# A change to a kernel

A Trainium2 kernel in raw Bass for eight cores. Each change is traced through the code before it is run; then its result is given, and at the end why.

## The inputs

The reference program's inputs, by name, type and shape, before any split over the cores:

~~~text
x: float32 [64, 64, 112, 112]
L0_conv_weight: float32 [64, 64]
L0_conv_bias: float32 [64]
L0_conv_offsets: int32 [64, 2]
L1_conv_weights: float32 [64, 8]
~~~

## The kernel

This version passes the check below.

~~~python
from contextlib import ExitStack
import concourse.bass as bass
from concourse import mybir
import numpy as np
CORES = 8
P = 128
C = 64
BATCH, H, W = 64, 112, 112
IMAGES = BATCH // CORES
HALVES = P // C
IMAGE = C * H * W
SHARE = IMAGES * IMAGE
NORM_GROUPS = 32
MEMBERS = P // NORM_GROUPS
PAD = 3
HALO = -(-(PAD * W + PAD) // 64) * 64
BANK = 512
PAIRS = IMAGES // 2
PLANE = H * W
PIECE = 4 * W
PIECES = PLANE // PIECE
GROUP_PIECES = 2
GROUP = GROUP_PIECES * PIECE
GROUPS = PLANE // GROUP
CHUNK_GROUPS = 2
CHUNK = CHUNK_GROUPS * GROUP
CHUNK_PIECES = CHUNK // PIECE
CHUNK_ROWS = CHUNK // W
CHUNKS = PLANE // CHUNK
SQUARES = CHUNKS + 1
PAIR_BUFS = 3
L0_SLOTS, L1_SLOTS = 2, 2
FIRST_SLOTS = L0_SLOTS + L1_SLOTS
LOW, HIGH = slice(0, C), slice(C, P)
DUOS_AFTER = [(0,) * 7, (0, 0, 1, 1, 1, 1, 1), (1,) * 7, (1,) * 7]
STATS_AFTER = [(0, 0, 0, 4, 0, 0, 4, 0, 4, 0, 4, 0, 4, 0), (1, 2, 2, 3, 2, 3, 3, 3, 3, 3, 3, 0, 0, 0),
               (0, 0, 1, 2, 2, 2, 3, 3, 3, 4, 4, 4, 0, 0), (0,) * 14]
STATS_END = [None] + [max(g for g in range(GROUPS) if pieces[g]) for pieces in STATS_AFTER[1:-1]] + [None]
GROUPS_BY_SCALAR = [(1, 3, 5, 7, 9, 11, 13), (1, 3, 7, 11), (3, 7, 11), ()]
GATHER_AFTER = [4, 5, 4, 4]
STORES_AHEAD = 2
EPS = 1e-5
SKIPPED = float(1 << 25)
assert PLANE % CHUNK == 0 and PIECE <= BANK and IMAGES * IMAGE + 2 * HALO < 1 << 24
assert all(sum(pieces) == PIECES for pieces in STATS_AFTER[1:-1])
assert CHUNK_GROUPS == 2 and sum(sum(duos) for duos in DUOS_AFTER) == (PAIRS - 1) * CHUNKS - 2
TAPS = 8
TAP_STRIDE = TAPS // 2
TAP_COLUMNS = P + (TAPS - 1) * HALVES
IDENTITY, SAME_GROUP, FIRST_TAP = 0, P, 2 * P
PARITY = FIRST_TAP + TAP_COLUMNS
ROW_LIMIT = PARITY + HALVES
SIGNS = ROW_LIMIT + HALVES
W0_ROW = SIGNS + MEMBERS - 1
W1_ROW = W0_ROW + C
BIAS = W1_ROW + TAPS
PARAMETERS = BIAS + 1
PLAIN_STATS, SWAPPED_STATS, PLAIN_MEAN, SWAPPED_MEAN, GROUP_BIAS = 0, 4, 8, 9, 10
def build(nc, x, offsets, parameters, out):
    f32, i32 = mybir.dt.float32, mybir.dt.int32
    ALU, ACT, AX = mybir.AluOpType, mybir.ActivationFunctionType, mybir.AxisListType.X
    x_pairs = x[HALO:HALO + SHARE].rearrange("(n p f) -> n p f", n=PAIRS, p=P)
    x_elements = x.rearrange("(n o) -> n o", o=1)
    out_pairs = out.rearrange("b c h w -> (b c h w)").rearrange("(n p f) -> n p f", n=PAIRS, p=P)
    channel_offsets = offsets.rearrange("(c h) d -> c h d", h=HALVES)[:, 0, :]
    channel_parameters = parameters.rearrange("(c h) d -> c h d", h=HALVES)[:, 0, :]
    with ExitStack() as ctx:
        def sb(name, shape, dt=f32):
            return ctx.enter_context(nc.sbuf_tensor(name, shape, dt))
        def sem(name):
            return ctx.enter_context(nc.semaphore(name))
        pairs = [sb(f"pairs{b}", [P, PLANE]) for b in range(PAIR_BUFS)]
        shifted = [sb(f"shifted{j}", [P, CHUNK]) for j in range(CHUNKS)]
        square_out = sb("square_out", [P, CHUNK], mybir.dt.bfloat16)
        params = sb("params", [P, PARAMETERS])
        identity = sb("identity", [P, C])
        group_mean = sb("group_mean", [P, C])
        group_share = sb("group_share", [P, C])
        w0_unmoved = sb("w0_unmoved", [P, C])
        w0_moved = sb("w0_moved", [P, C])
        w1_blocks = sb("w1_blocks", [P, C])
        w0_plain = sb("w0_plain", [P, 2, C])
        w0_swapped = sb("w0_swapped", [P, 2, C])
        w1_scaled = sb("w1_scaled", [P, 2, C])
        bias0 = sb("bias0", [P, 2, 1])
        bias_and_mean = sb("bias_and_mean", [P, 1])
        bias1 = sb("bias1", [P, 2, 2])
        shift_guess = sb("shift_guess", [P, 2, 1])
        group_bias = sb("group_bias", [P, 1])
        bn = sb("bn", [P, PIECES, 6])
        moments = sb("moments", [P, 3])
        x1_sums = sb("x1_sums", [P, 2, 2, GROUPS])
        x1_totals = sb("x1_totals", [P, 2])
        x_stats = sb("x_stats", [P, 2, 2, 3])
        x1_stats = sb("x1_stats", [P, 3])
        x_small = sb("x_small", [P, 6, 2])
        x1_small = sb("x1_small", [P, 6])
        offs = sb("offs", [P, 2], i32)
        offs_f = sb("offs_f", [P, 2])
        flat_shift = sb("flat_shift", [P, 1])
        unmoved = sb("unmoved", [P, 1])
        to_other = sb("to_other", [P, 1])
        gather_shift = sb("gather_shift", [P, 1])
        start = sb("start", [P, CHUNKS], i32)
        index = sb("index", [P, PAIRS, CHUNKS], i32)
        col_mask = sb("col_mask", [P, 2, PAD], i32)
        row_mask = sb("row_mask", [P, 2, PAD], i32)
        w1_diagonals = pairs[PAIR_BUFS - 1][:, 0:TAPS * C].rearrange("p (j c) -> p j c", j=TAPS)
        slots = [ctx.enter_context(nc.psum_tensor(f"slot{s}", [P, GROUP_PIECES, BANK], f32)) for s in range(L0_SLOTS)]
        l1_slots = [ctx.enter_context(nc.psum_tensor(f"l1_slot{s}", [P, GROUP_PIECES, BANK], f32))
                    for s in range(L1_SLOTS)]
        params_loaded, offsets_loaded = sem("params_loaded"), sem("offsets_loaded")
        matrices_ready, w1_spread, w1_placed = sem("matrices_ready"), sem("w1_spread"), sem("w1_placed")
        w1_taken = sem("w1_taken")
        starts_ready, index_ready, shifted_cleared = sem("starts_ready"), sem("index_ready"), sem("shifted_cleared")
        x_loaded = [[sem(f"x_loaded{b}_{j}") for j in range(CHUNKS)] for b in range(PAIR_BUFS)]
        stored = [[sem(f"stored{b}_{j}") for j in range(CHUNKS)] for b in range(PAIR_BUFS)]
        gathered = [sem(f"gathered{j}") for j in range(CHUNKS)]
        edges_fixed = sem("edges_fixed")
        x_summed, l0_filled, l1_filled = sem("x_summed"), sem("l0_filled"), sem("l1_filled")
        l0_added, l1_evacuated, l1_added = sem("l0_added"), sem("l1_evacuated"), sem("l1_added")
        l0_evacuated = sem("l0_evacuated")
        squares_summed = sem("squares_summed")
        moments_ready, plain_stats, stats_ready = sem("moments_ready"), sem("plain_stats"), sem("stats_ready")
        plain_mean = sem("plain_mean")
        variance_ready, root_ready = sem("variance_ready"), sem("root_ready")
        weights_ready, mean_ready, bias_ready = sem("weights_ready"), sem("mean_ready"), sem("bias_ready")
        dve_step = sem("dve_step")
        def column(at):
            return params[:, at:at + 1]
        bias_in = column(BIAS)
        def swapped(g):
            return g // CHUNK_GROUPS % 2 == 1 or g == GROUPS - 1
        def stores_of(j):
            return sum(1 + swapped(g) for g in {2 * j + (j == CHUNKS - 1), 2 * j})
        def pair(n):
            return pairs[n % PAIR_BUFS]
        def pair_uses(n):
            return n // PAIR_BUFS + 1
        def chunk_span(j):
            return slice(j * CHUNK, (j + 1) * CHUNK)
        def pieces_of(t, g):
            return t[:, g * GROUP:(g + 1) * GROUP].rearrange("p (b c) -> p b c", b=GROUP_PIECES)
        def shifted_pieces(g):
            return pieces_of(shifted[g // CHUNK_GROUPS], g % CHUNK_GROUPS)
        def slot_number(t):
            return t % FIRST_SLOTS if t < GROUPS else t % L0_SLOTS
        def slot_of(t):
            return (slots + l1_slots)[slot_number(t)][:, :, 0:PIECE]
        def by_scalar(t):
            return t % GROUPS in GROUPS_BY_SCALAR[t // GROUPS]
        def wait_l0_out(engine, t):
            scalars = sum(by_scalar(u) for u in range(t + 1))
            engine.wait_ge(l0_added, t + 1 - scalars)
            if scalars:
                engine.wait_ge(l0_evacuated, scalars)
        chains = [("x", 0)]
        for n in range(1, PAIRS):
            chains += [("x", n), ("x1", n - 1)]
        chains.append(("x1", PAIRS - 1))
        def x_chain(n):
            return chains.index(("x", n))
        def x1_chain(n):
            return chains.index(("x1", n))
        TOTAL = PAIRS * GROUPS
        duo_after, first = {}, 0
        for n in range(1, PAIRS):
            for i in range(CHUNKS):
                if DUOS_AFTER[n][i]:
                    duo_after[n, 2 * i] = first
                    first += 1
        leftover, last = range(first, TOTAL // 2 - CHUNKS), range(TOTAL // 2 - CHUNKS, TOTAL // 2)
        def duo_groups(d):
            n, i = divmod(d, CHUNKS)
            first_group = n * GROUPS + (4 * (i // 2) + i % 2 if i < CHUNKS - 1 else GROUPS - 2)
            return first_group, first_group + (2 if i < CHUNKS - 1 else 1)
        def x_turns(n):
            return [("stats", x_chain(n)), ("mean", x_chain(n))]
        turns = x_turns(0) + x_turns(1)
        for n in range(1, PAIRS):
            for g in range(GROUPS):
                if g == 2:
                    turns.append(("stats", x1_chain(n - 1)))
                if g == 4:
                    turns.append(("mean", x1_chain(n - 1)))
                if STATS_END[n] and g == STATS_END[n] + 2:
                    turns.append(("stats", x_chain(n + 1)))
                if (n, g) in duo_after:
                    turns += [("group", t) for t in duo_groups(duo_after[n, g])]
            if STATS_END[n]:
                turns.append(("mean", x_chain(n + 1)))
        for d in leftover:
            turns += [("group", t) for t in duo_groups(d)]
            if d == leftover[0]:
                turns.append(("stats", x1_chain(PAIRS - 1)))
        turns.append(("mean", x1_chain(PAIRS - 1)))
        in_l0_slots = {t: i % L0_SLOTS for i, t in enumerate(t for d in last[1::2] for t in duo_groups(d))}
        turns += [("group", t) for d in last[::2] for t in duo_groups(d)]
        l1_order = [t for kind, t in turns if kind == "group" and t // GROUPS < PAIRS - 1]
        l1_order += [t for d in last for t in duo_groups(d)]
        place = {t: q for q, t in enumerate(l1_order)}
        def taken_by_vector(t):
            at = [n for (n, g), d in duo_after.items() if t in duo_groups(d)]
            return swapped(t % GROUPS) and (t >= TOTAL - GROUPS or at == [PAIRS - 1])
        def wait_l1_out(engine, t):
            by_vector = taken_by_vector(t)
            count = sum(taken_by_vector(u) == by_vector for u in l1_order[:place[t] + 1])
            engine.wait_ge(l1_added if by_vector else l1_evacuated, count)
        def wait_turn(engine, turn):
            at = turns.index(turn)
            if at < L1_SLOTS:
                return
            if at < 2 * L1_SLOTS:
                wait_l0_out(engine, GROUPS - 1)
                return
            kind, number = turns[at - L1_SLOTS]
            if kind == "group":
                wait_l1_out(engine, number)
            else:
                engine.wait_ge(variance_ready if kind == "stats" else bias_ready, number + 1)
        def turn_slot(turn):
            return l1_slots[turns.index(turn) % L1_SLOTS]
        def l1_slot_of(t):
            return (slots[in_l0_slots[t]] if t in in_l0_slots else turn_slot(("group", t)))[:, :, 0:PIECE]
        def stats_bank(kind, number):
            return turn_slot((kind, number))[:, 0, :]
        def piece_of(n, g, k):
            return pieces_of(pair(n), g)[:, k, :]
        block = ctx.enter_context(nc.Block())
        @block.sync
        def _(sp):
            def load(n, j):
                if n >= PAIR_BUFS:
                    sp.wait_ge(stored[n % PAIR_BUFS][j], 16 * stores_of(j) * pair_uses(n - PAIR_BUFS))
                elif n == PAIR_BUFS - 1 and j == 0:
                    sp.wait_ge(w1_placed, 1)
                sp.dma_start(pair(n)[:, chunk_span(j)], x_pairs[n, :, chunk_span(j)]) \
                    .then_inc(x_loaded[n % PAIR_BUFS][j], 16)
            def store_groups(n, first, end, done):
                span = slice(first * GROUP, end * GROUP)
                if not swapped(first):
                    sp.dma_start(out_pairs[n, :, span], pair(n)[:, span]).then_inc(done, 16)
                else:
                    sp.dma_start(out_pairs[n, LOW, span], pair(n)[HIGH, span]).then_inc(done, 16)
                    sp.dma_start(out_pairs[n, HIGH, span], pair(n)[LOW, span]).then_inc(done, 16)
            def store(n, j):
                for t in (n * GROUPS + 2 * j, n * GROUPS + 2 * j + 1):
                    wait_l1_out(sp, t)
                done = stored[n % PAIR_BUFS][j]
                if swapped(2 * j) == swapped(2 * j + 1):
                    store_groups(n, 2 * j, 2 * j + 2, done)
                else:
                    for g in (2 * j, 2 * j + 1):
                        store_groups(n, g, g + 1, done)
            for rows in (LOW, HIGH):
                sp.dma_start(params[rows, :], channel_parameters).then_inc(params_loaded, 16)
            for n in range(PAIR_BUFS):
                if n > 0:
                    sp.wait_ge(gathered[0 if n == 1 else CHUNKS - 1], 16)
                for j in range(CHUNKS):
                    load(n, j)
            for n in range(PAIR_BUFS, PAIRS):
                for j in range(CHUNKS + STORES_AHEAD):
                    if j < CHUNKS:
                        store(n - PAIR_BUFS, j)
                    if j >= STORES_AHEAD:
                        load(n, j - STORES_AHEAD)
            for n in range(PAIRS - PAIR_BUFS, PAIRS):
                for j in range(CHUNKS):
                    store(n, j)
            for b in range(PAIR_BUFS):
                for j in range(CHUNKS):
                    sp.wait_ge(stored[b][j], 16 * stores_of(j) * len(range(b, PAIRS, PAIR_BUFS)))
        @block.gpsimd
        def _(pool):
            nc.gpsimd.iota(start[:], [[CHUNK, CHUNKS]], base=HALO, channel_multiplier=PLANE).then_inc(starts_ready, 1)
            for j in range(CHUNKS):
                nc.gpsimd.memset(shifted[j][:], 0.0).then_inc(shifted_cleared, 1)
            pool.wait_ge(matrices_ready, 1)
            for j in range(TAPS):
                nc.gpsimd.tensor_scalar(w1_diagonals[:, j, :], identity[:], column(W1_ROW + j), 1.0,
                                        ALU.mult, ALU.mult).then_inc(w1_spread, 1)
            pool.wait_ge(shifted_cleared, CHUNKS)
            for n in range(PAIRS):
                pool.wait_ge(index_ready, n + 1)
                pool.wait_ge(x_loaded[n % PAIR_BUFS][GATHER_AFTER[n]], 16 * pair_uses(n))
                for j in range(CHUNKS):
                    if n > 0:
                        pool.wait_ge(l0_filled, (n - 1) * GROUPS + (j + 1) * CHUNK_GROUPS)
                    nc.gpsimd.indirect_dma_start(
                        shifted[j][:], None, x_elements,
                        bass.IndirectOffsetOnAxis(ap=index[:, n, j:j + 1], axis=0),
                        bounds_check=SHARE + 2 * HALO - 1, oob_is_err=False).then_inc(gathered[j], 16)
        @block.scalar
        def _(act):
            squares = 0
            def square(n, first, end):
                nonlocal squares
                wait_l0_out(act, n * GROUPS + end - 1)
                if squares > 0:
                    act.wait_ge(squares_summed, squares)
                at = squares % SQUARES
                nc.scalar.activation(square_out[:, 0:(end - first) * GROUP], pair(n)[:, first * GROUP:end * GROUP],
                                     ACT.Square, bias=shift_guess[:, n % 2, :],
                                     accum_out=x1_sums[:, n % 2, 1, at:at + 1]).then_inc(squares_summed, 1)
                squares += 1
            def layer1(t):
                n, g = divmod(t, GROUPS)
                if g == 0:
                    act.wait_ge(bias_ready, x1_chain(n) + 1)
                act.wait_ge(l1_filled, place[t] + 1)
                side = int(swapped(g))
                nc.scalar.activation(pieces_of(pair(n), g), l1_slot_of(t), ACT.Identity,
                                     bias=bias1[:, n % 2, side:side + 1]).then_inc(l1_evacuated, 1)
            def layer0(t):
                n, g = divmod(t, GROUPS)
                act.wait_ge(bias_ready, x_chain(n) + 1)
                act.wait_ge(l0_filled, t + 1)
                nc.scalar.activation(pieces_of(pair(n), g), slot_of(t), ACT.Identity, bias=bias0[:, n % 2, :],
                                     accum_out=x1_sums[:, n % 2, 0, g:g + 1]).then_inc(l0_evacuated, 1)
            def duo(d):
                for t in duo_groups(d):
                    if not taken_by_vector(t):
                        layer1(t)
            def x_root(n):
                act.wait_ge(variance_ready, x_chain(n) + 1)
                nc.scalar.activation(x_small[:, 2, :], x_small[:, 1, :], ACT.Sqrt).then_inc(root_ready, 1)
            def x1_root(n):
                act.wait_ge(variance_ready, x1_chain(n) + 1)
                nc.scalar.activation(x1_small[:, 2:3], x1_small[:, 1:2], ACT.Sqrt).then_inc(root_ready, 1)
            for rows in (LOW, HIGH):
                act.dma_start(offs[rows, :], channel_offsets).then_inc(offsets_loaded, 16)
            act.wait_ge(w1_placed, 1)
            nc.scalar.activation(w1_blocks[:], slots[0][:, 0, 0:C], ACT.Identity).then_inc(w1_taken, 1)
            x_root(0)
            for n in range(PAIRS):
                for g in range(GROUPS):
                    if n == 0 and by_scalar(g):
                        layer0(g)
                    if g == 2 and n > 0:
                        x1_root(n - 1)
                    if STATS_END[n] and g == STATS_END[n] + 2:
                        x_root(n + 1)
                    if g == 0 and n > 1:
                        square(n - 1, GROUPS - 1, GROUPS)
                    elif g == GROUPS - 1:
                        square(n, g - 1, g)
                    elif g > 0 and g % CHUNK_GROUPS == 0:
                        square(n, g - CHUNK_GROUPS, g)
                    at, side = g - g % 2, g % 2
                    if (n, at) in duo_after:
                        t = duo_groups(duo_after[n, at])[side]
                        if not taken_by_vector(t):
                            layer1(t)
                    if n > 0 and by_scalar(n * GROUPS + g):
                        layer0(n * GROUPS + g)
                if n == 0:
                    square(0, GROUPS - 1, GROUPS)
                    x_root(1)
            square(PAIRS - 1, GROUPS - 1, GROUPS)
            for d in leftover:
                if d == leftover[-1]:
                    x1_root(PAIRS - 1)
                duo(d)
            for d in last:
                duo(d)
        @block.vector
        def _(dve):
            steps = 0
            def then(ins):
                nonlocal steps
                steps += 1
                ins.then_inc(dve_step, 1)
                dve.wait_ge(dve_step, steps)
            V = nc.vector
            V.memset(to_other[LOW, :], float(C * PLANE))
            V.memset(to_other[HIGH, :], -float(C * PLANE))
            V.memset(x1_sums[:, :, 1, SQUARES:], 0.0)
            dve.wait_ge(offsets_loaded, 32)
            then(V.tensor_copy(offs_f[:], offs[:]))
            then(V.scalar_tensor_tensor(flat_shift[:], offs_f[:, 0:1], float(W), offs_f[:, 1:2], ALU.mult, ALU.add))
            then(V.tensor_scalar(unmoved[:], flat_shift[:], 0.0, None, ALU.is_equal))
            then(V.scalar_tensor_tensor(gather_shift[:], unmoved[:], SKIPPED, flat_shift[:], ALU.mult, ALU.add))
            then(V.tensor_tensor(gather_shift[:], gather_shift[:], to_other[:], ALU.add))
            dve.wait_ge(starts_ready, 1)
            for n in range(PAIRS):
                V.tensor_scalar(index[:, n, :], start[:], gather_shift[:], float(n * HALVES * IMAGE),
                                ALU.add, ALU.add).then_inc(index_ready, 1)
            dve.wait_ge(params_loaded, 32)
            V.tensor_scalar(identity[:], params[:, IDENTITY:IDENTITY + P:HALVES], 1.0, None, ALU.mult)
            V.tensor_scalar(group_mean[:], params[:, SAME_GROUP:SAME_GROUP + P:HALVES], 1 / HALVES, None, ALU.mult)
            V.tensor_scalar(group_share[:], params[:, SAME_GROUP:SAME_GROUP + P:HALVES], 1 / (HALVES * PLANE), None,
                            ALU.mult).then_inc(matrices_ready, 1)
            for side in range(2):
                for k in range(PAD):
                    past, op = ((0.0, ALU.is_lt), (float(PAD - 1), ALU.is_gt))[side]
                    V.tensor_scalar(row_mask[:, side, k:k + 1], offs_f[:, 0:1], float(k), past, ALU.add, op)
                    V.tensor_scalar(col_mask[:, side, k:k + 1], offs_f[:, 1:2], float(k), past, ALU.add, op)
            w0_rows = params[:, W0_ROW:W0_ROW + C]
            then(V.tensor_scalar(w0_unmoved[:], w0_rows, unmoved[:], None, ALU.mult))
            then(V.tensor_tensor(w0_moved[:], w0_rows, w0_unmoved[:], ALU.subtract))
            def piece_stats(n, k):
                if k % CHUNK_PIECES == 0:
                    dve.wait_ge(x_loaded[n % PAIR_BUFS][k // CHUNK_PIECES], 16 * pair_uses(n))
                return V.bn_stats(bn[:, k, :], pair(n)[:, k * PIECE:(k + 1) * PIECE])
            def x_moments():
                then(V.bn_aggr(moments[:, 0:2], bn[:].rearrange("p k s -> p (k s)")))
                V.tensor_scalar(moments[:, 2:3], column(SIGNS), moments[:, 0:1], None, ALU.mult) \
                    .then_inc(moments_ready, 1)
            def next_pieces(n, first, end):
                for k in range(first, end):
                    ins = piece_stats(n, k)
                    if k == PIECES - 1:
                        then(ins)
                        x_moments()
            def x_variance(n):
                stats = x_stats[:, n % 2, :, :]
                dve.wait_ge(stats_ready, x_chain(n) + 1)
                bank = stats_bank("stats", x_chain(n))
                V.tensor_copy(stats[:, 0, :], bank[:, PLAIN_STATS:PLAIN_STATS + 3])
                then(V.tensor_copy(stats[:, 1, :], bank[:, SWAPPED_STATS:SWAPPED_STATS + 3]))
                V.scalar_tensor_tensor(shift_guess[:, n % 2, :], stats[:, 0, 0:1], -1.0, group_bias[:],
                                       ALU.mult, ALU.subtract)
                V.tensor_tensor(bias_and_mean[:], bias_in, stats[:, 0, 0:1], ALU.add)
                then(V.tensor_tensor(x_small[:, 0, :], stats[:, :, 2], stats[:, :, 2], ALU.mult))
                V.scalar_tensor_tensor(x_small[:, 1, :], x_small[:, 0, :], EPS, stats[:, :, 1], ALU.add, ALU.add) \
                    .then_inc(variance_ready, 1)
            def x_weights(n):
                s = x_small
                dve.wait_ge(root_ready, x_chain(n) + 1)
                then(V.reciprocal(s[:, 0, :], s[:, 2, :]))
                then(V.tensor_tensor(s[:, 3, :], s[:, 0, :], s[:, 1, :], ALU.mult))
                then(V.scalar_tensor_tensor(s[:, 4, :], s[:, 3, :], -0.5, s[:, 0, :], ALU.mult, ALU.mult))
                then(V.scalar_tensor_tensor(s[:, 5, :], s[:, 4, :], 1.5, s[:, 0, :], ALU.add, ALU.mult))
                V.scalar_tensor_tensor(w0_plain[:, n % 2, :], w0_unmoved[:], s[:, 5, 0:1], identity[:],
                                       ALU.mult, ALU.add)
                V.tensor_scalar(w0_swapped[:, n % 2, :], w0_moved[:], s[:, 5, 1:2], None, ALU.mult) \
                    .then_inc(weights_ready, 1)
            def x_bias(n):
                dve.wait_ge(mean_ready, x_chain(n) + 1)
                bank = stats_bank("mean", x_chain(n))
                V.tensor_tensor(bias0[:, n % 2, :], bias_and_mean[:], bank[:, PLAIN_MEAN:PLAIN_MEAN + 1],
                                ALU.subtract).then_inc(bias_ready, 1)
                dve.wait_ge(bias_ready, x_chain(n) + 1)
            def x1_moments(n):
                dve.wait_ge(squares_summed, (n + 1) * SQUARES)
                V.reduce_sum(x1_totals[:], x1_sums[:, n % 2, :, :], AX).then_inc(moments_ready, 1)
            def x1_variance(n):
                s = x1_small
                dve.wait_ge(stats_ready, x1_chain(n) + 1)
                bank = stats_bank("stats", x1_chain(n))
                V.tensor_copy(x1_stats[:, 2:3], bank[:, SWAPPED_STATS:SWAPPED_STATS + 1])
                then(V.tensor_copy(x1_stats[:, 0:2], bank[:, PLAIN_STATS:PLAIN_STATS + 2]))
                then(V.tensor_tensor(s[:, 0:1], x1_stats[:, 0:1], shift_guess[:, n % 2, :], ALU.add))
                then(V.scalar_tensor_tensor(s[:, 4:5], s[:, 0:1], s[:, 0:1], x1_stats[:, 1:2],
                                            ALU.mult, ALU.subtract))
                V.tensor_scalar(s[:, 1:2], s[:, 4:5], -1.0, EPS, ALU.mult, ALU.add).then_inc(variance_ready, 1)
            def x1_weights(n):
                s = x1_small
                dve.wait_ge(root_ready, x1_chain(n) + 1)
                then(V.reciprocal(s[:, 0:1], s[:, 2:3]))
                then(V.scalar_tensor_tensor(s[:, 3:4], s[:, 0:1], s[:, 1:2], s[:, 0:1], ALU.mult, ALU.mult))
                then(V.tensor_scalar(s[:, 4:5], s[:, 3:4], -0.5, 1.5, ALU.mult, ALU.add))
                then(V.tensor_tensor(s[:, 5:6], s[:, 0:1], s[:, 4:5], ALU.mult))
                V.scalar_tensor_tensor(w1_scaled[:, n % 2, :], w1_blocks[:], s[:, 5:6], identity[:],
                                       ALU.mult, ALU.add).then_inc(weights_ready, 1)
            def x1_bias(n):
                dve.wait_ge(mean_ready, x1_chain(n) + 1)
                bank = stats_bank("mean", x1_chain(n))
                V.tensor_tensor(bias1[:, n % 2, 0:1], x1_stats[:, 0:1], bank[:, PLAIN_MEAN:PLAIN_MEAN + 1],
                                ALU.subtract)
                V.tensor_tensor(bias1[:, n % 2, 1:2], x1_stats[:, 2:3], bank[:, SWAPPED_MEAN:SWAPPED_MEAN + 1],
                                ALU.subtract).then_inc(bias_ready, 1)
            def edge(n, j):
                dve.wait_ge(gathered[j], 16 * (n + 1))
                mean = x_stats[:, n % 2, 1, 0:1].unsqueeze(2)
                for side, at in ((0, 0), (1, CHUNKS - 1)):
                    if j == at:
                        first = side * (CHUNK - PAD * W)
                        outer = shifted[j][:, first:first + PAD * W].rearrange("p (h w) -> p h w", w=W)
                        then(V.copy_predicated(outer, row_mask[:, side, :].unsqueeze(2).to_broadcast([P, PAD, W]),
                                               mean.to_broadcast([P, PAD, W])))
                columns = bass.AP(tensor=shifted[j], offset=0,
                                  ap=[[CHUNK, P], [W, CHUNK_ROWS], [W - PAD, 2], [1, PAD]])
                V.copy_predicated(
                    columns, col_mask[:].unsqueeze(1).to_broadcast([P, CHUNK_ROWS, 2, PAD]),
                    mean.unsqueeze(3).to_broadcast([P, CHUNK_ROWS, 2, PAD])).then_inc(edges_fixed, 1)
            def layer0(n, g):
                t = n * GROUPS + g
                dve.wait_ge(l0_filled, t + 1)
                V.tensor_scalar(pieces_of(pair(n), g), slot_of(t), bias0[:, n % 2, :], None,
                                ALU.add, ALU.add, accum_out=x1_sums[:, n % 2, 0, g:g + 1]).then_inc(l0_added, 1)
            def swapped_group(t):
                n, g = divmod(t, GROUPS)
                dve.wait_ge(l1_filled, place[t] + 1)
                V.tensor_scalar(pieces_of(pair(n), g), l1_slot_of(t), bias1[:, n % 2, 1:2], None,
                                ALU.add).then_inc(l1_added, 1)
            for k in range(PIECES):
                ins = piece_stats(0, k)
            then(ins)
            x_moments()
            dve.wait_ge(stats_ready, 1)
            then(V.tensor_copy(group_bias[:], stats_bank("stats", 0)[:, GROUP_BIAS:GROUP_BIAS + 1]))
            x_variance(0)
            x_weights(0)
            edge(0, 0)
            x_bias(0)
            edge(0, 1)
            for n in range(PAIRS):
                has_next = n + 1 < PAIRS
                taken = 0
                for g in range(GROUPS):
                    if g % 2 == 1 and (n, g - 1) in duo_after:
                        t = duo_groups(duo_after[n, g - 1])[1]
                        if taken_by_vector(t):
                            dve.wait_ge(bias_ready, x1_chain(t // GROUPS) + 1)
                            swapped_group(t)
                    if not by_scalar(n * GROUPS + g):
                        layer0(n, g)
                    if g % CHUNK_GROUPS == 0 and 2 <= g // CHUNK_GROUPS + 2 < CHUNKS:
                        edge(n, g // CHUNK_GROUPS + 2)
                    if n > 0:
                        if g == 0:
                            x1_moments(n - 1)
                        if g == 1:
                            x1_variance(n - 1)
                        if g == 2:
                            x1_weights(n - 1)
                        if g == 3:
                            x1_bias(n - 1)
                    if has_next:
                        next_pieces(n + 1, taken, taken + STATS_AFTER[n][g])
                        taken += STATS_AFTER[n][g]
                        if STATS_END[n]:
                            if g == STATS_END[n] + 1:
                                x_variance(n + 1)
                            if g == STATS_END[n] + 2:
                                x_weights(n + 1)
                                edge(n + 1, 0)
                if n == 0:
                    next_pieces(1, taken, PIECES)
                    x_variance(1)
                    dve.wait_ge(w1_taken, 1)
                    x_weights(1)
                    edge(1, 0)
                if has_next:
                    x_bias(n + 1)
                    edge(n + 1, 1)
            x1_moments(PAIRS - 1)
            x1_variance(PAIRS - 1)
            x1_weights(PAIRS - 1)
            x1_bias(PAIRS - 1)
            dve.wait_ge(bias_ready, x1_chain(PAIRS - 1) + 1)
            for d in last:
                swapped_group(duo_groups(d)[1])
        @block.tensor
        def _(pe):
            beside = None
            def from_shifted(t, k):
                n, g = divmod(t, GROUPS)
                if k == 0:
                    if g % CHUNK_GROUPS == 0:
                        pe.wait_ge(edges_fixed, n * CHUNKS + g // CHUNK_GROUPS + 1)
                    pe.wait_ge(x_summed, t + 1)
                into, weight = slot_of(t)[:, k, :], w0_swapped[:, n % 2, :]
                piece = shifted_pieces(g)[:, k, :]
                nc.tensor.matmul(into[HIGH, :], weight[LOW, :], piece[LOW, :], start=False, stop=True)
                ins = nc.tensor.matmul(into[LOW, :], weight[HIGH, :], piece[HIGH, :], start=False, stop=True)
                if k == GROUP_PIECES - 1:
                    ins.then_inc(l0_filled, 1)
            def layer1(t, k):
                n, g = divmod(t, GROUPS)
                if g == 0 and k == 0:
                    pe.wait_ge(weights_ready, x1_chain(n) + 1)
                if k == 0:
                    if t not in in_l0_slots:
                        wait_turn(pe, ("group", t))
                    elif place[t] - 2 * L1_SLOTS in [place[u] for u in in_l0_slots]:
                        wait_l1_out(pe, l1_order[place[t] - 2 * L1_SLOTS])
                    else:
                        wait_l0_out(pe, TOTAL - 1)
                into, weight, piece = l1_slot_of(t)[:, k, :], w1_scaled[:, n % 2, :], piece_of(n, g, k)
                to_low, to_high = (HIGH, LOW) if swapped(g) else (LOW, HIGH)
                nc.tensor.matmul(into[to_low, :], weight[LOW, :], piece[LOW, :], start=True, stop=True)
                ins = nc.tensor.matmul(into[to_high, :], weight[HIGH, :], piece[HIGH, :], start=True, stop=True)
                if k == GROUP_PIECES - 1:
                    ins.then_inc(l1_filled, 1)
            def in_swapped_tiles(k):
                if beside is not None:
                    work, t = beside
                    work(t, k)
            def layer0(n, g):
                nonlocal beside
                t = n * GROUPS + g
                if g == 0:
                    pe.wait_ge(weights_ready, x_chain(n) + 1)
                if t == FIRST_SLOTS - 1:
                    pe.wait_ge(bias_ready, 1)
                used_by = [u for u in range(t) if slot_number(u) == slot_number(t)]
                if used_by:
                    wait_l0_out(pe, used_by[-1])
                weight = w0_plain[:, n % 2, :]
                for k in range(GROUP_PIECES):
                    into, piece = slot_of(t)[:, k, :], piece_of(n, g, k)
                    nc.tensor.matmul(into[LOW, :], weight[LOW, :], piece[LOW, :], start=True, stop=False)
                    ins = nc.tensor.matmul(into[HIGH, :], weight[HIGH, :], piece[HIGH, :], start=True, stop=False)
                    if k == GROUP_PIECES - 1:
                        ins.then_inc(x_summed, 1)
                    in_swapped_tiles(k)
                beside = from_shifted, t
            def duo_behind(d):
                nonlocal beside
                for k in range(GROUP_PIECES):
                    layer1(duo_groups(d)[0], k)
                    in_swapped_tiles(k)
                beside = layer1, duo_groups(d)[1]
            def duo(d):
                for k in range(GROUP_PIECES):
                    for t in duo_groups(d):
                        layer1(t, k)
            def finish_group():
                nonlocal beside
                for k in range(GROUP_PIECES):
                    in_swapped_tiles(k)
                beside = None
            def x_group_stats(n):
                number = x_chain(n)
                pe.wait_ge(moments_ready, number + 1)
                wait_turn(pe, ("stats", number))
                bank = stats_bank("stats", number)
                for rows in (LOW, HIGH):
                    ins = nc.tensor.matmul(bank[rows, PLAIN_STATS:PLAIN_STATS + 3], group_mean[rows, :],
                                           moments[rows, :], start=True, stop=True)
                ins.then_inc(plain_stats, 1)
                pe.wait_ge(plain_stats, number + 1)
                for rows, others in ((LOW, HIGH), (HIGH, LOW)):
                    ins = nc.tensor.matmul(bank[others, SWAPPED_STATS:SWAPPED_STATS + 3], group_mean[rows, :],
                                           moments[rows, :], start=True, stop=True)
                ins.then_inc(stats_ready, 1)
            def x1_group_stats(n):
                number = x1_chain(n)
                pe.wait_ge(moments_ready, number + 1)
                wait_turn(pe, ("stats", number))
                bank = stats_bank("stats", number)
                for rows in (LOW, HIGH):
                    ins = nc.tensor.matmul(bank[rows, PLAIN_STATS:PLAIN_STATS + 2], group_share[rows, :],
                                           x1_totals[rows, :], start=True, stop=True)
                ins.then_inc(plain_stats, 1)
                pe.wait_ge(plain_stats, number + 1)
                for rows, others in ((LOW, HIGH), (HIGH, LOW)):
                    ins = nc.tensor.matmul(bank[others, SWAPPED_STATS:SWAPPED_STATS + 1], group_share[rows, :],
                                           x1_totals[rows, 0:1], start=True, stop=True)
                ins.then_inc(stats_ready, 1)
            def x_mean_product(n):
                number = x_chain(n)
                pe.wait_ge(weights_ready, number + 1)
                wait_turn(pe, ("mean", number))
                bank = stats_bank("mean", number)
                mean = x_stats[:, n % 2, :, 0]
                at = slice(PLAIN_MEAN, PLAIN_MEAN + 1)
                for rows in (LOW, HIGH):
                    ins = nc.tensor.matmul(bank[rows, at], w0_plain[rows, n % 2, :], mean[rows, 0:1],
                                           start=True, stop=False)
                ins.then_inc(plain_mean, 1)
                pe.wait_ge(plain_mean, number + 1)
                for rows, others in ((LOW, HIGH), (HIGH, LOW)):
                    ins = nc.tensor.matmul(bank[others, at], w0_swapped[rows, n % 2, :], mean[rows, 1:2],
                                           start=False, stop=True)
                ins.then_inc(mean_ready, 1)
            def x1_mean_product(n):
                number = x1_chain(n)
                pe.wait_ge(weights_ready, number + 1)
                wait_turn(pe, ("mean", number))
                bank = stats_bank("mean", number)
                for rows in (LOW, HIGH):
                    ins = nc.tensor.matmul(bank[rows, PLAIN_MEAN:PLAIN_MEAN + 1], w1_scaled[rows, n % 2, :],
                                           x1_stats[rows, 0:1], start=True, stop=True)
                ins.then_inc(plain_mean, 1)
                pe.wait_ge(plain_mean, number + 1)
                for rows, others in ((LOW, HIGH), (HIGH, LOW)):
                    ins = nc.tensor.matmul(bank[others, SWAPPED_MEAN:SWAPPED_MEAN + 1], w1_scaled[rows, n % 2, :],
                                           x1_stats[rows, 0:1], start=True, stop=True)
                ins.then_inc(mean_ready, 1)
            pe.wait_ge(matrices_ready, 1)
            pe.wait_ge(params_loaded, 32)
            for rows in (LOW, HIGH):
                nc.tensor.matmul(stats_bank("stats", 0)[rows, GROUP_BIAS:GROUP_BIAS + 1], group_mean[rows, :], bias_in[rows, :],
                                 start=True, stop=True)
            pe.wait_ge(w1_spread, TAPS)
            for j in range(TAPS):
                at = FIRST_TAP + (TAPS - 1 - j) * HALVES
                for rows in (LOW, HIGH):
                    ins = nc.tensor.matmul(slots[0][rows, 0, 0:C], params[rows, at:at + P:HALVES], w1_diagonals[rows, j, :],
                                           start=j == 0, stop=j == TAPS - 1)
            ins.then_inc(w1_placed, 1)
            x_group_stats(0)
            x_mean_product(0)
            pe.wait_ge(w1_taken, 1)
            for n in range(PAIRS):
                for g in range(GROUPS):
                    layer0(n, g)
                    if n > 0:
                        if g == 2:
                            x1_group_stats(n - 1)
                        if g == 4:
                            x1_mean_product(n - 1)
                    if STATS_END[n] and g == STATS_END[n] + 2:
                        x_group_stats(n + 1)
                    if (n, g) in duo_after:
                        duo_behind(duo_after[n, g])
                    elif n > 0 and g % 2 == 0:
                        finish_group()
                finish_group()
                if n == 0:
                    x_group_stats(1)
                if n + 1 < PAIRS:
                    x_mean_product(n + 1)
            for d in leftover:
                duo(d)
                if d == leftover[0]:
                    x1_group_stats(PAIRS - 1)
            x1_mean_product(PAIRS - 1)
            for d in last:
                duo(d)
def _constants():
    partition = np.arange(P)
    half, member = partition % HALVES, partition % MEMBERS
    same_group = np.kron(np.eye(NORM_GROUPS), np.ones((MEMBERS, MEMBERS)))
    first_tap = (partition // HALVES * TAP_STRIDE * HALVES + half)[:, None]
    taps = (np.arange(TAP_COLUMNS)[None, :] - (TAPS - 1) * HALVES - first_tap) % P == 0
    parity = np.stack([half == 0, half == 1], axis=1)
    far = 4 * H
    limits = np.stack([np.where(half == 0, 0, -far), np.where(half == 1, PAD - 1, far)], axis=1)
    signs = np.array([[1, 1, -1, -1], [1, -1, 1, -1], [1, -1, -1, 1]])[:, member].T
    return np.concatenate([np.eye(P), same_group, taps, parity, limits, signs], axis=1).astype(np.float32)
def kernel(**inputs):
    import concourse.bacc as bacc
    from concourse.bass_utils import run_bass_kernel_spmd
    nc = bacc.Bacc("TRN2", target_bir_lowering=False, num_devices=CORES)
    w0, w1, b0, offsets = (np.repeat(np.asarray(inputs[name]), HALVES, axis=0) for name in
                           ("L0_conv_weight", "L1_conv_weights", "L0_conv_bias", "L0_conv_offsets"))
    shared = {"in_offsets": offsets,
              "in_parameters": np.concatenate([_constants(), w0, w1, b0[:, None]], axis=1)}
    x = np.ascontiguousarray(inputs["x"]).reshape(-1)
    around = np.zeros(HALO, x.dtype)
    x = np.concatenate([around, x, around])
    per_core = [{"in_x": x[c * SHARE:(c + 1) * SHARE + 2 * HALO], **shared}
                for c in range(CORES)]
    args = [nc.dram_tensor(name, a.shape, mybir.dt.from_np(a.dtype), kind="ExternalInput").ap()
            for name, a in per_core[0].items()]
    out = nc.dram_tensor("out", (IMAGES, C, H, W), mybir.dt.float32, kind="ExternalOutput").ap()
    build(nc, *args, out)
    results = run_bass_kernel_spmd(nc, per_core, core_ids=list(range(CORES))).results
    return np.concatenate([r["out"] for r in results])
~~~

## The check

Each version is built for the chip and then run in the instruction-level simulator with its race detector on. The run must end, and the outputs must be finite and agree with the reference within bounds. A version can fail by a data race, a semaphore race, a deadlock, NaN or inf, wrong values, a read of memory that it has not written, or a refusal by the build. The simulator fills memory that was never written with NaN and refuses most reads of bytes that still belong to an earlier tile.

## Change 1, to the kernel above

~~~diff
--- before.py
+++ after.py
@@ -103,8 +103,12 @@
         gather_shift = sb("gather_shift", [P, 1])
         start = sb("start", [P, CHUNKS], i32)
         index = sb("index", [P, PAIRS, CHUNKS], i32)
-        col_mask = sb("col_mask", [P, 2, PAD], i32)
-        row_mask = sb("row_mask", [P, 2, PAD], i32)
+        col_mask = sb("col_mask", [P, 2, PAD])
+        row_mask = sb("row_mask", [P, 2, PAD])
+        col_kept = sb("col_kept", [P, 2, PAD])
+        row_kept = sb("row_kept", [P, 2, PAD])
+        col_mean = sb("col_mean", [P, 2, PAD])
+        row_mean = sb("row_mean", [P, 2, PAD])
         w1_diagonals = pairs[PAIR_BUFS - 1][:, 0:TAPS * C].rearrange("p (j c) -> p j c", j=TAPS)
         slots = [ctx.enter_context(nc.psum_tensor(f"slot{s}", [P, GROUP_PIECES, BANK], f32)) for s in range(L0_SLOTS)]
         l1_slots = [ctx.enter_context(nc.psum_tensor(f"l1_slot{s}", [P, GROUP_PIECES, BANK], f32))
@@ -116,7 +120,7 @@
         x_loaded = [[sem(f"x_loaded{b}_{j}") for j in range(CHUNKS)] for b in range(PAIR_BUFS)]
         stored = [[sem(f"stored{b}_{j}") for j in range(CHUNKS)] for b in range(PAIR_BUFS)]
         gathered = [sem(f"gathered{j}") for j in range(CHUNKS)]
-        edges_fixed = sem("edges_fixed")
+        masks_ready, pool_step, edges_fixed = sem("masks_ready"), sem("pool_step"), sem("edges_fixed")
         x_summed, l0_filled, l1_filled = sem("x_summed"), sem("l0_filled"), sem("l1_filled")
         l0_added, l1_evacuated, l1_added = sem("l0_added"), sem("l1_evacuated"), sem("l1_added")
         l0_evacuated = sem("l0_evacuated")
@@ -281,16 +285,57 @@
                 nc.gpsimd.tensor_scalar(w1_diagonals[:, j, :], identity[:], column(W1_ROW + j), 1.0,
                                         ALU.mult, ALU.mult).then_inc(w1_spread, 1)
             pool.wait_ge(shifted_cleared, CHUNKS)
+            pool.wait_ge(masks_ready, 1)
+            steps = 0
+            def then(ins):
+                nonlocal steps
+                steps += 1
+                ins.then_inc(pool_step, 1)
+                pool.wait_ge(pool_step, steps)
+            def gather(n, j):
+                nc.gpsimd.indirect_dma_start(
+                    shifted[j][:], None, x_elements, bass.IndirectOffsetOnAxis(ap=index[:, n, j:j + 1], axis=0),
+                    bounds_check=SHARE + 2 * HALO - 1, oob_is_err=False).then_inc(gathered[j], 16)
+            def edge_means(n):
+                pool.wait_ge(weights_ready, x_chain(n) + 1)
+                mean = x_stats[:, n % 2, 1, 0:1]
+                nc.gpsimd.tensor_scalar(row_mean[:], row_mask[:], mean, 1.0, ALU.mult, ALU.mult)
+                then(nc.gpsimd.tensor_scalar(col_mean[:], col_mask[:], mean, 1.0, ALU.mult, ALU.mult))
+            def edge(n, j):
+                pool.wait_ge(gathered[j], 16 * (n + 1))
+                for side, at in ((0, 0), (1, CHUNKS - 1)):
+                    if j == at:
+                        first = side * (CHUNK - PAD * W)
+                        outer = shifted[j][:, first:first + PAD * W].rearrange("p (h w) -> p h w", w=W)
+                        kept, mean = (t[:, side, :].unsqueeze(2).to_broadcast([P, PAD, W]) for t in (row_kept, row_mean))
+                        then(nc.gpsimd.tensor_tensor(outer, outer, kept, ALU.mult))
+                        then(nc.gpsimd.tensor_tensor(outer, outer, mean, ALU.add))
+                columns = bass.AP(tensor=shifted[j], offset=0,
+                                  ap=[[CHUNK, P], [W, CHUNK_ROWS], [W - PAD, 2], [1, PAD]])
+                kept, mean = (t[:].unsqueeze(1).to_broadcast([P, CHUNK_ROWS, 2, PAD]) for t in (col_kept, col_mean))
+                then(nc.gpsimd.tensor_tensor(columns, columns, kept, ALU.mult))
+                nc.gpsimd.tensor_tensor(columns, columns, mean, ALU.add).then_inc(edges_fixed, 1)
+            pool.wait_ge(index_ready, 1)
+            pool.wait_ge(x_loaded[0][GATHER_AFTER[0]], 16)
+            for j in range(CHUNKS):
+                gather(0, j)
+            edge_means(0)
+            for j in range(2):
+                edge(0, j)
             for n in range(PAIRS):
-                pool.wait_ge(index_ready, n + 1)
-                pool.wait_ge(x_loaded[n % PAIR_BUFS][GATHER_AFTER[n]], 16 * pair_uses(n))
                 for j in range(CHUNKS):
-                    if n > 0:
-                        pool.wait_ge(l0_filled, (n - 1) * GROUPS + (j + 1) * CHUNK_GROUPS)
-                    nc.gpsimd.indirect_dma_start(
-                        shifted[j][:], None, x_elements,
-                        bass.IndirectOffsetOnAxis(ap=index[:, n, j:j + 1], axis=0),
-                        bounds_check=SHARE + 2 * HALO - 1, oob_is_err=False).then_inc(gathered[j], 16)
+                    if j + 2 < CHUNKS:
+                        edge(n, j + 2)
+                    if n + 1 < PAIRS:
+                        if j == 0:
+                            pool.wait_ge(index_ready, n + 2)
+                            pool.wait_ge(x_loaded[(n + 1) % PAIR_BUFS][GATHER_AFTER[n + 1]], 16 * pair_uses(n + 1))
+                        pool.wait_ge(l0_filled, n * GROUPS + (j + 1) * CHUNK_GROUPS)
+                        gather(n + 1, j)
+                if n + 1 < PAIRS:
+                    edge_means(n + 1)
+                    for j in range(2):
+                        edge(n + 1, j)
         @block.scalar
         def _(act):
             squares = 0
@@ -395,7 +440,10 @@
                 for k in range(PAD):
                     past, op = ((0.0, ALU.is_lt), (float(PAD - 1), ALU.is_gt))[side]
                     V.tensor_scalar(row_mask[:, side, k:k + 1], offs_f[:, 0:1], float(k), past, ALU.add, op)
-                    V.tensor_scalar(col_mask[:, side, k:k + 1], offs_f[:, 1:2], float(k), past, ALU.add, op)
+                    ins = V.tensor_scalar(col_mask[:, side, k:k + 1], offs_f[:, 1:2], float(k), past, ALU.add, op)
+            then(ins)
+            V.tensor_scalar(row_kept[:], row_mask[:], -1.0, 1.0, ALU.mult, ALU.add)
+            V.tensor_scalar(col_kept[:], col_mask[:], -1.0, 1.0, ALU.mult, ALU.add).then_inc(masks_ready, 1)
             w0_rows = params[:, W0_ROW:W0_ROW + C]
             then(V.tensor_scalar(w0_unmoved[:], w0_rows, unmoved[:], None, ALU.mult))
             then(V.tensor_tensor(w0_moved[:], w0_rows, w0_unmoved[:], ALU.subtract))
@@ -471,20 +519,6 @@
                                 ALU.subtract)
                 V.tensor_tensor(bias1[:, n % 2, 1:2], x1_stats[:, 2:3], bank[:, SWAPPED_MEAN:SWAPPED_MEAN + 1],
                                 ALU.subtract).then_inc(bias_ready, 1)
-            def edge(n, j):
-                dve.wait_ge(gathered[j], 16 * (n + 1))
-                mean = x_stats[:, n % 2, 1, 0:1].unsqueeze(2)
-                for side, at in ((0, 0), (1, CHUNKS - 1)):
-                    if j == at:
-                        first = side * (CHUNK - PAD * W)
-                        outer = shifted[j][:, first:first + PAD * W].rearrange("p (h w) -> p h w", w=W)
-                        then(V.copy_predicated(outer, row_mask[:, side, :].unsqueeze(2).to_broadcast([P, PAD, W]),
-                                               mean.to_broadcast([P, PAD, W])))
-                columns = bass.AP(tensor=shifted[j], offset=0,
-                                  ap=[[CHUNK, P], [W, CHUNK_ROWS], [W - PAD, 2], [1, PAD]])
-                V.copy_predicated(
-                    columns, col_mask[:].unsqueeze(1).to_broadcast([P, CHUNK_ROWS, 2, PAD]),
-                    mean.unsqueeze(3).to_broadcast([P, CHUNK_ROWS, 2, PAD])).then_inc(edges_fixed, 1)
             def layer0(n, g):
                 t = n * GROUPS + g
                 dve.wait_ge(l0_filled, t + 1)
@@ -503,9 +537,7 @@
             then(V.tensor_copy(group_bias[:], stats_bank("stats", 0)[:, GROUP_BIAS:GROUP_BIAS + 1]))
             x_variance(0)
             x_weights(0)
-            edge(0, 0)
             x_bias(0)
-            edge(0, 1)
             for n in range(PAIRS):
                 has_next = n + 1 < PAIRS
                 taken = 0
@@ -517,8 +549,6 @@
                             swapped_group(t)
                     if not by_scalar(n * GROUPS + g):
                         layer0(n, g)
-                    if g % CHUNK_GROUPS == 0 and 2 <= g // CHUNK_GROUPS + 2 < CHUNKS:
-                        edge(n, g // CHUNK_GROUPS + 2)
                     if n > 0:
                         if g == 0:
                             x1_moments(n - 1)
@@ -536,16 +566,13 @@
                                 x_variance(n + 1)
                             if g == STATS_END[n] + 2:
                                 x_weights(n + 1)
-                                edge(n + 1, 0)
                 if n == 0:
                     next_pieces(1, taken, PIECES)
                     x_variance(1)
                     dve.wait_ge(w1_taken, 1)
                     x_weights(1)
-                    edge(1, 0)
                 if has_next:
                     x_bias(n + 1)
-                    edge(n + 1, 1)
             x1_moments(PAIRS - 1)
             x1_variance(PAIRS - 1)
             x1_weights(PAIRS - 1)
~~~

### Trace

1. Hunks in order.
 - Masks become f32; `col_kept`, `row_kept`, `col_mean`, `row_mean` are added, each [P, 2, 3].
 - Semaphores `masks_ready` and `pool_step` are added.
 - The gpsimd block gets `then`, `gather`, `edge_means`, `edge` and a new loop interleaving edges of pair n with gathers of pair n+1.
 - The vector block computes the kept masks and increments `masks_ready`.
 - The vector `edge` and its five call sites go, and with them `dve.wait_ge(gathered[j], ...)` and some `then` waits.

2. Space. The total is near the limit, so bytes per partition are added, each tensor rounded up to 32. `pairs` 3·50176 = 150528; `shifted` 7·7168 = 50176; `square_out` 3584; `params` 478·4, rounded to 1920; six [P,64] tensors 1536; three [P,2,64] tensors 1536; `bn` 672; `x1_sums` 224; sixteen small tensors 512; `x_stats` and `x_small` 128; `index` 128; six mask tensors 192. The sum is 211136. The Trainium skill's SBUF page leaves about 208 KiB, so it fits with about 1,700 bytes spare.

3. Operand legality. GpSimd now runs `tensor_tensor` and `tensor_scalar` only on SBUF f32 tensors; `x_stats` is SBUF, so no PSUM is touched. `columns` is [[1792,P],[112,16],[109,2],[1,3]]: partitions in dim 0 and three free dims, last element 15·112+109+2 = 1791, inside the row. The broadcast kept and mean operands have shape [P,16,2,3]; the row ones are [P,3,112]. `tensor_scalar(..., mean, 1.0, mult, mult)` has the form of the `w1_diagonals` instruction. No illegal operand appears.

4. Arithmetic. Masks are 1.0 or 0.0 from `is_lt`/`is_gt`; kept is `mask*-1+1`. A masked element becomes x·0 + mean; an unmasked one becomes x·1 + 0. Could x be NaN? `shifted[j]` is memset to 0 before gathers (`shifted_cleared` >= 7), and skipped channels keep finite contents. At a corner, the row pass sets the mean and the column pass sets it again. The result equals the predicated copy.

5. First writes of the new names. `row_mask` and `col_mask` are followed by `then(ins)` before the kept masks read them. `row_kept` precedes `col_kept`, whose completion raises `masks_ready`; the vector queue is strict FIFO, so both are written when `pool.wait_ge(masks_ready, 1)` passes. `row_mean` and `col_mean` are written in `edge_means`, the second through `then`. Each Q7 core finishes its share of one instruction before the next, so completion of `col_mean` on all cores covers `row_mean`.

6. Is the Pool chain in one edge safe? The GPSIMD page warns that consecutive Pool instructions are no barrier between cores. Every multiply is wrapped in `then` before its add, and the row add is waited before the column multiply. The final add is not waited; the next Pool work is on another `shifted` tensor.

7. Can `edge_means(n+1)` overwrite `col_mean` while the final add of edge (n,6) still reads it? Between them stands, at j = 6, `pool.wait_ge(l0_filled, n*GROUPS + 14)`. The PE reaches that only after `edges_fixed >= n*7+7`, raised by that add. The overwrite is ordered. The same wait covers gather(n+1,j) against PE reads of `shifted[j]` and against edge (n,j).

8. `x_stats`: written by `x_variance(n)`, read after `weights_ready >= x_chain(n)+1`. The chains are x0=0, x1=1, x2=3, x3=5, with the x1 chains at 2, 4, 6, 7, so the thresholds are 1, 2, 4, 6. All increments are Vector's, in order, after the stats copies. Reuse by `x_variance(n+2)`: for n = 0 it comes in Vector's pair 1 iteration at g = 11, after `layer0(1, ...)` waited on `l0_filled` past 14, which depended on pair 0's edges and so on `edge_means(0)`. That is closed.

9. What did Vector's lost waits protect? Vector no longer touches `shifted`, and no Vector write depends on gathers: `index` is written once. `x_weights` ends with an unwaited increment, but `x_bias` waits `mean_ready`, and the next use of `x_small` is far behind other waits. `dve_step` counts by its own `steps`, so removed calls leave no gap.

10. Deadlock at the start. The gather of pair 0 needs `index_ready` and `masks_ready`, which need only loads and `starts_ready`, raised by the first Pool instruction. `w1_spread` is issued before these waits, so the PE can place w1, make stats, and Vector can reach `x_weights(0)`, releasing `edge_means(0)`. SP waits on `gathered[0]` and `gathered[6]`, both issued before `edge_means(0)`.

11. Middle trip, n = 0, j = 0: edge(0,2), then `x_loaded[1][5]` (pair 1 is loading after `gathered[0]`), then `l0_filled >= 2`, supplied by edges 0 and 1 already done. At j = 6 no new edge is due; `l0_filled >= 14` needs edges up to 6, done at j = 4. PE's `finish_group` at the pair's end issues group 13 before any pair 1 work.

12. The dangerous trip is n = 2, j = 0: after edge(2,2) Pool waits for `x_loaded[0][4] >= 32` before edge(2,3). Load(3,4) sits on SP behind store(0,6), which needs layer 1 groups 12 and 13 of pair 0. Do those need edge(2,3)? Five duos run in pair 1, d5 at (2,0), d6 = (12,13) at (2,2). On the PE, group 12 runs at (2,2) beside `from_shifted(2,2)`, which needs chunk 1; group 13 runs beside `layer0(2,3)`. Neither needs chunk 3.

13. Their evacuation: both are Scalar's, at g = 2 and g = 3. Scalar first does `x1_root(1)` and `square(2,0,2)`; Vector gives the variance at g = 1, with `stats_ready` from the PE at g = 2. Slots: group 12 waits for group 11 out (Scalar, g = 1); group 13 waits for that variance. Vector's `next_pieces(3, ...)` at g = 2 to 4 needs chunks 0 and 1 of pair 3, whose loads sit on SP behind store(0,2) and store(0,3), whose groups 4 to 7 ran in pair 1. Everything completes with edges up to chunk 2, so load(3,4) is issued and Pool continues.

14. Last trip: at n = 2's end `edge_means(3)` needs `weights_ready >= 6`, from `x_weights(3)` at Vector g = 13, which needs `x_group_stats(3)` on the PE at that g and no pair 3 edge. For n = 3 only the edges 2 to 6 run; their gathers were issued. No cycle.

15. Semaphores: `edges_fixed` is raised only by Pool, in j order, so PE's thresholds n·7+j+1 match. `gathered[j]` for pair n+1 is issued only after pair n's increments were consumed through `l0_filled`. `pool_step` has one incrementing and waiting engine.

16. Weighing: no failure was found. The riskiest new access is the `col_mean` overwrite, closed by the `l0_filled` wait at j = 6; the riskiest wait is `x_loaded[0][4]` in trip n = 2, which depends only on chunks 0 to 2. A pass is the forecast.

Verdict before the run: it passes the check (chance of passing: 87 in 100).

### Result

The version passed the check. It also gave the right result on a Trainium2 chip.

## Why change 1 passed

A near version failed with a data race:

~~~text
RaceCondition: Single-core race (core 0)
WRITE(row_mask) without proper synchronization with prior op WRITE(row_mask) which is DVE instruction #26, but this WRITE is only synchronized with DVE instructions through #8.
Prior Instruction I-825 : DVE TensorScalarPtr out=[dt.float32@row_mask_set+5:[[6, 128], [1, 1]]] in=[dt.float32@offs_f_set:[[2, 128], [1, 1]], 2, 2] op0=AluOpType.add reverse0=False op1=AluOpType.is_gt reverse1=False apply_transpose=False is_tensor_scalar_addr=False is_scalar_tensor_tensor=False is_tensor_tensor_scan=False negate_second_output=False 
[cut]
~~~

From that version to this one:

~~~diff
--- before.py
+++ after.py
@@ -441,7 +441,6 @@
                     past, op = ((0.0, ALU.is_lt), (float(PAD - 1), ALU.is_gt))[side]
                     V.tensor_scalar(row_mask[:, side, k:k + 1], offs_f[:, 0:1], float(k), past, ALU.add, op)
-                    V.tensor_scalar(col_mask[:, side, k:k + 1], offs_f[:, 1:2], float(k), past, ALU.add, op)
-            then(V.tensor_scalar(row_mask[:, 1, PAD - 1:PAD], offs_f[:, 0:1], float(PAD - 1), float(PAD - 1),
-                                 ALU.add, ALU.is_gt))
+                    ins = V.tensor_scalar(col_mask[:, side, k:k + 1], offs_f[:, 1:2], float(k), past, ALU.add, op)
+            then(ins)
             V.tensor_scalar(row_kept[:], row_mask[:], -1.0, 1.0, ALU.mult, ALU.add)
             V.tensor_scalar(col_kept[:], col_mask[:], -1.0, 1.0, ALU.mult, ALU.add).then_inc(masks_ready, 1)
~~~

The near version broke in the mask code on Vector, where one engine writes tiny tensors and then reads them. The loop leaves twelve mask writes with no wait between them. `then(ins)` waits for the last, a `col_mask` write. Vector's queue is strict FIFO, so the eleven earlier writes are covered before `row_kept` and `col_kept` read the masks. Each mask element is written once, so no two loop writes need an order.

The near version instead rewrote `row_mask[:, 1, PAD - 1:PAD]` inside its `then`. That is element 5, which the loop had already written. Its wait comes after the second write, and nothing separated the two. The message says so: the prior write is DVE instruction #26 at `row_mask_set+5`, with scalars 2 and 2 and `is_gt`. Counting Vector instructions gives #26 as the loop's `row_mask` write for side 1, k 2. #8 is the `gather_shift` addition, the last one waited for.

The rule comes from the message: two writes of the same bytes on Vector need a wait or an explicit drain between them. The Trainium skill's VectorE page says the DRAIN does not make a same-engine read-after-write safe; it measures no write-after-write case.

On Pool, `then` after each multiply and after the row add, and the `l0_filled` wait at the last chunk before the next `edge_means`, keep the new edge code ordered.

The trace in hindsight. The forecast was right. Step 5 decided the mask hunk: it names `then(ins)` as the wait before the kept masks read them, though it does not note that each element is written once, which is what the near version broke. Steps 6 and 7 close the Pool read-after-write and the `col_mean` overwrite; steps 12 and 13 close the riskiest wait. Recounted: 211136 bytes with about 1,700 spare, chain thresholds 1, 2, 4, 6, and groups 12 and 13 of pair 0 issued around (2, 2). Step 1 miscounts: the diff removes six call sites of Vector's `edge`, not five, namely `edge(0, 0)`, `edge(0, 1)`, `edge(n, g // CHUNK_GROUPS + 2)`, `edge(n + 1, 0)`, `edge(1, 0)` and `edge(n + 1, 1)`; nothing later rests on that count. The result settles for the simulator the doubts about space, operands and deadlock. The chip's right result is reported for this run only.

To carry over. When a change adds a wait behind a run of small same-engine writes, check that the waited instruction is the last of that run and does not itself rewrite bytes that an earlier, unwaited one wrote.
